# Edge-window set-up of the sorted-edge path in a four-layer GNN kernel: window starts, destination bases and lane masks

A Trainium2 kernel in Tile, reviewed for correctness before it was run.

## The reference

~~~python
import numpy as np
import jax
import jax.numpy as jnp
def _softmax(x, axis=-1):
    return jax.nn.softmax(x, axis=axis)
def _gelu(x):
    return jax.nn.gelu(x, approximate=True)
def _silu(x):
    return jax.nn.silu(x)
def _sigmoid(x):
    return jax.nn.sigmoid(x)
def _layernorm(x, axis=-1, eps=1e-05):
    m = jnp.mean(x, axis=axis, keepdims=True)
    v = jnp.var(x, axis=axis, keepdims=True)
    return (x - m) / jnp.sqrt(v + eps)
def _scatter_add(tgt, idx, src, axis=0):
    return tgt.at[idx].add(src)
def _segment_sum(src, seg, n):
    return jax.ops.segment_sum(src, seg, n)
kernel_name = 'mk_gnn_preln_d1_gnn_r8_e49cb8'
def setup_inputs(seed: int=0):
    np.random.seed(seed)
    _w = jnp.asarray
    def _rec_inputs():
        import jax
        import jax.numpy as jnp
        _gk = jax.random.key(seed)
        x = -0.0003713 + 1 * jax.random.normal(jax.random.fold_in(_gk, 1), (6250, 256), jnp.float32)
        src = jax.random.randint(jax.random.fold_in(_gk, 2), (100000,), 0, 6250, jnp.int32)
        dst = jax.random.randint(jax.random.fold_in(_gk, 3), (100000,), 0, 6250, jnp.int32)
        _o = jnp.argsort(dst, stable=True)
        src = src[_o]
        dst = dst[_o]
        return (x, src, dst)
    x, src, dst = _rec_inputs()
    def _L0_gnn_setup():
        import jax, jax.numpy as jnp
        import numpy as np
        N = 6250
        E = 100000
        C = 256
        NOUT = 64
        NL = 4
        def _glorot(key, shape):
            fan_in, fan_out = (shape[-2], shape[-1])
            lim = np.sqrt(6.0 / (fan_in + fan_out)).astype(np.float32)
            return jax.random.uniform(key, shape, jnp.float32, -lim, lim)
        key = jax.random.key(seed)
        ks = jax.random.split(key, 16)
        inp = {'x': jax.random.normal(ks[0], (N, C), jnp.float32), 'src': jax.random.randint(ks[1], (E,), 0, N, jnp.int32), 'dst': jax.random.randint(ks[2], (E,), 0, N, jnp.int32), 'W1s': _glorot(ks[3], (NL - 1, C, C)), 'b1s': jax.random.normal(ks[4], (NL - 1, C), jnp.float32) * 0.01, 'W2s': _glorot(ks[5], (NL - 1, C, C)), 'b2s': jax.random.normal(ks[6], (NL - 1, C), jnp.float32) * 0.01, 'W3s': _glorot(ks[7], (NL - 1, C, C)), 'b3s': jax.random.normal(ks[8], (NL - 1, C), jnp.float32) * 0.01, 'cW1': _glorot(ks[9], (C, C)), 'cb1': jax.random.normal(ks[10], (C,), jnp.float32) * 0.01, 'cW2': _glorot(ks[11], (C, NOUT)), 'cb2': jax.random.normal(ks[12], (NOUT,), jnp.float32) * 0.01, 'cW3': _glorot(ks[13], (NOUT, C)), 'cb3': jax.random.normal(ks[14], (C,), jnp.float32) * 0.01}
        return inp
    _L0_gnn_all = _L0_gnn_setup()
    _L0_gnn_in = {k: v for k, v in _L0_gnn_all.items() if k in ('W1s', 'b1s', 'W2s', 'b2s', 'W3s', 'b3s', 'cW1', 'cb1', 'cW2', 'cb2', 'cW3', 'cb3')}
    del _L0_gnn_all
    return {'x': x, 'src': src, 'dst': dst, 'L0_gnn_W1s': _L0_gnn_in['W1s'], 'L0_gnn_b1s': _L0_gnn_in['b1s'], 'L0_gnn_W2s': _L0_gnn_in['W2s'], 'L0_gnn_b2s': _L0_gnn_in['b2s'], 'L0_gnn_W3s': _L0_gnn_in['W3s'], 'L0_gnn_b3s': _L0_gnn_in['b3s'], 'L0_gnn_cW1': _L0_gnn_in['cW1'], 'L0_gnn_cb1': _L0_gnn_in['cb1'], 'L0_gnn_cW2': _L0_gnn_in['cW2'], 'L0_gnn_cb2': _L0_gnn_in['cb2'], 'L0_gnn_cW3': _L0_gnn_in['cW3'], 'L0_gnn_cb3': _L0_gnn_in['cb3']}
def reference(x, src, dst, L0_gnn_W1s, L0_gnn_b1s, L0_gnn_W2s, L0_gnn_b2s, L0_gnn_W3s, L0_gnn_b3s, L0_gnn_cW1, L0_gnn_cb1, L0_gnn_cW2, L0_gnn_cb2, L0_gnn_cW3, L0_gnn_cb3):
    import jax
    import jax.numpy as jnp
    def _L0_gnn_ref(x, src, dst, W1s, b1s, W2s, b2s, W3s, b3s, cW1, cb1, cW2, cb2, cW3, cb3):
        import jax, jax.numpy as jnp
        import numpy as np
        N = 6250
        E = 100000
        C = 256
        NOUT = 64
        NL = 4
        def _glorot(key, shape):
            fan_in, fan_out = (shape[-2], shape[-1])
            lim = np.sqrt(6.0 / (fan_in + fan_out)).astype(np.float32)
            return jax.random.uniform(key, shape, jnp.float32, -lim, lim)
        def agg(h):
            return jax.ops.segment_sum(h[src], dst, num_segments=N)
        for l in range(NL - 1):
            h = x + agg(x)
            h = jax.nn.relu(h @ W1s[l] + b1s[l])
            h = jax.nn.relu(h @ W2s[l] + b2s[l])
            x = h @ W3s[l] + b3s[l]
        h = x + agg(x)
        h = jax.nn.relu(h @ cW1 + cb1)
        h = jax.nn.relu(h @ cW2 + cb2)
        return h @ cW3 + cb3
    h = jnp.maximum(_layernorm(x, axis=-1), 0.0)
    x = x + _L0_gnn_ref(h, src, dst, L0_gnn_W1s, L0_gnn_b1s, L0_gnn_W2s, L0_gnn_b2s, L0_gnn_W3s, L0_gnn_b3s, L0_gnn_cW1, L0_gnn_cb1, L0_gnn_cW2, L0_gnn_cb2, L0_gnn_cW3, L0_gnn_cb3)
    return x
_drawn_inputs = setup_inputs
def setup_inputs(seed=0):
    import zlib
    import numpy as np
    out = dict(_drawn_inputs(seed))
    spreads = {}
    factors = {'x': 36.531,
     'L0_gnn_b1s': 64.0,
     'L0_gnn_b2s': 39.015,
     'L0_gnn_b3s': 29.823,
     'L0_gnn_cb1': 200.0,
     'L0_gnn_cb2': 200.0,
     'L0_gnn_cb3': 200.0}
    for name, (base, spread) in spreads.items():
        noise = np.random.default_rng([zlib.crc32(name.encode()), seed]).standard_normal(out[name].shape)
        drawn = base * np.exp(spread * noise) if base else spread * noise
        out[name] = jnp.asarray(drawn.astype(out[name].dtype))
    for name, factor in factors.items():
        out[name] = (out[name] * factor).astype(out[name].dtype)
    return out
~~~

## The kernel before

This version gave wrong values:

~~~text
output 0 (6250, 256): relative error 1.804e-01 (under 2e-2 is asked for); farthest at (6246, 8): 36528.40234375 for 6054.705078125
~~~

~~~python
from contextlib import ExitStack
import concourse.bass as bass
import concourse.tile as tile
from concourse import mybir
from concourse.masks import make_identity
from concourse._compat import with_exitstack
F32 = mybir.dt.float32
I32 = mybir.dt.int32
U8 = mybir.dt.uint8
F32R = mybir.dt.float32r
AF = mybir.ActivationFunctionType
OP = mybir.AluOpType
PSUM = bass.MemoryType.PSUM
DRAM = bass.MemoryType.DRAM
P = 128
@with_exitstack
def any_edges(
    ctx: ExitStack,
    tc: tile.TileContext,
    x: bass.AP,
    src: bass.AP,
    dst: bass.AP,
    W1s: bass.AP,
    b1s: bass.AP,
    W2s: bass.AP,
    b2s: bass.AP,
    W3s: bass.AP,
    b3s: bass.AP,
    cW1: bass.AP,
    cb1: bass.AP,
    cW2: bass.AP,
    cb2: bass.AP,
    cW3: bass.AP,
    cb3: bass.AP,
    out: bass.AP,
):
    nc = tc.nc
    N, C = x.shape
    (E,) = src.shape
    NLAYER = W1s.shape[0]
    NOUT = cW2.shape[1]
    EPS = 1e-5
    KC = C // P
    NT = -(-N // P)
    LAST = N - (NT - 1) * P
    EC = -(-E // P)
    NB = NT + 1
    NTILE = (E + NT * (P - 1)) // P
    GR = 16
    NSLOT = -(-(NTILE + 1) // GR) * GR
    AHEAD = 8
    GN = 4
    groups = [(t, min(GN, NT - t)) for t in range(0, NT, GN)]
    const = ctx.enter_context(tc.tile_pool(name="const", bufs=1))
    dram = ctx.enter_context(tc.tile_pool(name="dram", bufs=1, space=DRAM))
    ident = const.tile([P, P], F32, name="ident")
    make_identity(nc, ident)
    iota_lo = const.tile([P, P], F32, name="iota_lo")
    nc.gpsimd.iota(iota_lo, pattern=[[1, P]], base=0, channel_multiplier=0,
                   allow_small_or_imprecise_dtypes=True)
    eps = const.tile([P, 1], F32, name="eps")
    nc.vector.memset(eps, EPS)
    zrow = const.tile([1, C], F32, name="zrow")
    nc.vector.memset(zrow, 0.0)
    acc = const.tile([P, NT * C], F32, name="acc")
    idx = const.tile([P, NSLOT], I32, name="idx")
    lo = const.tile([P, NSLOT], F32, name="lo")
    off = const.tile([1, NSLOT], I32, name="off")
    slots = dram.tile([P * NSLOT, 1], I32, name="slots")
    tables = [dram.tile([N + 1, C], F32, name=f"table{l}") for l in range(NLAYER + 1)]
    for tb in tables:
        nc.scalar.dma_start(out=tb[N:N + 1, :], in_=zrow)
    def rows_io(ap, t0, n, sb, load):
        whole = n if t0 + n < NT or LAST == P else n - 1
        if whole:
            d = ap[t0 * P:(t0 + whole) * P, :].rearrange("(t p) c -> p t c", p=P)
            s = sb[:, :whole, :]
            nc.sync.dma_start(out=s if load else d, in_=d if load else s)
        if whole < n:
            d = ap[(t0 + whole) * P:N, :]
            s = sb[:LAST, whole, :]
            nc.sync.dma_start(out=s if load else d, in_=d if load else s)
    def load_x(pool, t0, n):
        xt = pool.tile([P, GN, C], F32, name="xt", bufs=3)
        if t0 + n == NT and LAST < P:
            nc.vector.memset(xt[:, n - 1, :], 0.0)
        rows_io(x, t0, n, xt, True)
        return xt
    acc3 = acc.rearrange("p (t c) -> p t c", c=C)
    def norm_relu(pool):
        for t0, n in groups:
            xt = load_x(pool, t0, n)
            for i in range(n):
                stats = pool.tile([P, nc.vector.BN_STATS_DIM], F32, name="stats")
                nc.vector.bn_stats(stats, xt[:, i, :])
                mv = pool.tile([P, nc.vector.BN_AGGR_DIM], F32, name="mv")
                nc.vector.bn_aggr(mv, stats)
                std = pool.tile([P, 1], F32, name="std")
                nc.scalar.activation(std, mv[:, 1:2], AF.Sqrt, bias=eps)
                rstd = pool.tile([P, 1], F32, name="rstd")
                nc.vector.reciprocal(rstd, std)
                h = pool.tile([P, C], F32, name="h")
                nc.vector.tensor_scalar(h, xt[:, i, :], mv[:, 0:1], rstd[:, 0:1],
                                        op0=OP.subtract, op1=OP.mult)
                nc.scalar.activation(acc3[:, t0 + i, :], h, AF.Relu)
            rows_io(tables[0], t0, n, acc3[:, t0:t0 + n, :], False)
    with tc.tile_pool(name="prep", bufs=1) as prep, tc.tile_pool(
        name="norm", bufs=2
    ) as norm, tc.tile_pool(
        name="prep_ps", bufs=2, space=PSUM
    ) as pps, tc.tile_pool(name="prep_ps1", bufs=1, space=PSUM) as pps1:
        fill = prep.tile([P, NSLOT], I32, name="fill")
        nc.vector.memset(fill, N * P)
        nc.sync.dma_start(
            out=slots.rearrange("(p t) one -> p (t one)", p=P), in_=fill
        )
        full, rest = divmod(E, EC)
        dst_i = prep.tile([P, EC], I32, name="dst_i")
        nc.vector.memset(dst_i, NT * P)
        src_i = prep.tile([P, EC], I32, name="src_i")
        nc.vector.memset(src_i, N)
        for a, e in ((dst_i, dst), (src_i, src)):
            nc.sync.dma_start(
                out=a[:full, :], in_=e[0:full * EC].rearrange("(p c) -> p c", c=EC)
            )
            if rest:
                nc.sync.dma_start(
                    out=a[full:full + 1, :rest],
                    in_=e[full * EC:E].rearrange("(p c) -> p c", p=1),
                )
        hi_i = prep.tile([P, EC], I32, name="hi_i")
        nc.vector.tensor_scalar(hi_i, dst_i, 7, None, op0=OP.arith_shift_right)
        hi = prep.tile([P, EC], F32, name="hi")
        nc.vector.tensor_copy(hi, hi_i)
        lo_i = prep.tile([P, EC], I32, name="lo_i")
        nc.vector.tensor_scalar(lo_i, dst_i, P - 1, None, op0=OP.bitwise_and)
        packed = prep.tile([P, EC], I32, name="packed")
        nc.vector.tensor_scalar(packed, src_i, 7, None, op0=OP.logical_shift_left)
        nc.vector.tensor_tensor(packed, packed, lo_i, OP.bitwise_or)
        ones = prep.tile([P, P], F32, name="ones")
        nc.vector.memset(ones, 1.0)
        ones_row = prep.tile([P, EC], F32, name="ones_row")
        nc.vector.memset(ones_row, 1.0)
        before_i = prep.tile([P, P], I32, name="before_i")
        nc.gpsimd.iota(before_i, pattern=[[1, P]], base=0, channel_multiplier=-1)
        before = prep.tile([P, P], F32, name="before")
        nc.vector.tensor_scalar(before, before_i, 0.0, None, op0=OP.is_gt)
        iota_t = prep.tile([P, NSLOT], F32, name="iota_t")
        nc.gpsimd.iota(iota_t, pattern=[[1, NSLOT]], base=0, channel_multiplier=0,
                       allow_small_or_imprecise_dtypes=True)
        eq = prep.tile([P, NB, EC], U8, name="eq")
        cnt = prep.tile([P, NB], F32, name="cnt")
        for b in range(NB):
            nc.vector.tensor_scalar(eq[:, b, :], hi, float(b), None, op0=OP.is_equal,
                                    op1=OP.add, accum_out=cnt[:, b:b + 1])
        tot = pps1.tile([P, NB], F32, name="tot")
        nc.tensor.matmul(tot, ones, cnt, start=True, stop=True)
        tiles_i = prep.tile([P, NB], I32, name="tiles_i")
        nc.vector.tensor_scalar(tiles_i, tot, float(P - 1), None, op0=OP.add)
        nc.vector.tensor_scalar(tiles_i, tiles_i, 7, None, op0=OP.arith_shift_right)
        tiles = prep.tile([P, NB], F32, name="tiles")
        nc.vector.tensor_copy(tiles, tiles_i)
        ends = prep.tile([P, NB], F32, name="ends")
        nc.vector.tensor_tensor_scan(ends, ones_row[:, :NB], tiles, 0.0, op0=OP.mult, op1=OP.add)
        base = prep.tile([P, NB], F32, name="base")
        nc.vector.tensor_sub(base, ends, tiles)
        nc.vector.tensor_scalar(base, base, float(P), -1.0, op0=OP.mult, op1=OP.add)
        prior = pps1.tile([P, NB], F32, name="prior")
        nc.tensor.matmul(prior, before, cnt, start=True, stop=True)
        nc.vector.tensor_add(base, base, prior)
        tot_t = pps1.tile([P, 1], F32, name="tot_t")
        nc.tensor.matmul(tot_t[:NB], cnt, ones[:, :1], start=True, stop=True)
        tt_i = prep.tile([P, 1], I32, name="tt_i")
        nc.vector.tensor_scalar(tt_i[:NB], tot_t[:NB], float(P - 1), None, op0=OP.add)
        nc.vector.tensor_scalar(tt_i[:NB], tt_i[:NB], 7, None, op0=OP.arith_shift_right)
        tt = prep.tile([P, 1], F32, name="tt")
        nc.vector.tensor_copy(tt[:NB], tt_i[:NB])
        start_t = pps1.tile([P, 1], F32, name="tot_t")
        nc.tensor.matmul(start_t[:NB], before[:NB, :NB], tt[:NB], start=True, stop=True)
        first = prep.tile([P, 1], F32, name="first")
        nc.vector.tensor_copy(first[:NB], start_t[:NB])
        begun = prep.tile([P, NSLOT], F32, name="begun")
        nc.vector.tensor_scalar(begun[:NT], iota_t[:NT], first[:NT, 0:1], None, op0=OP.is_ge)
        for s in range(0, NSLOT, 512):
            w = min(512, NSLOT - s)
            row = pps1.tile([1, 512], F32, name="row")
            nc.tensor.matmul(row[:, :w], ones[:NT, :1], begun[:NT, s:s + w], start=True, stop=True)
            nc.vector.tensor_scalar(off[:, s:s + w], row[:, :w], -1.0, float(C),
                                    op0=OP.add, op1=OP.mult)
        rank = prep.tile([P, EC], F32, name="rank")
        nc.vector.memset(rank, 0.0)
        for b in range(NB):
            run = pps.tile([P, EC], F32, name="run")
            nc.vector.tensor_tensor_scan(run, ones_row, eq[:, b, :], base[:, b:b + 1],
                                         op0=OP.mult, op1=OP.add)
            nc.vector.copy_predicated(rank, eq[:, b, :], run)
        slot = prep.tile([P, EC], I32, name="slot")
        nc.vector.tensor_copy(slot, rank)
        lane = prep.tile([P, EC], I32, name="lane")
        nc.vector.tensor_scalar(lane, slot, P - 1, None, op0=OP.bitwise_and)
        nc.vector.tensor_scalar(slot, slot, 7, None, op0=OP.arith_shift_right)
        addr = prep.tile([P, EC], I32, name="addr")
        nc.vector.scalar_tensor_tensor(addr, lane, float(NSLOT), slot, op0=OP.mult, op1=OP.add)
        scatters = []
        for c in range(EC):
            st = nc.gpsimd.indirect_dma_start(
                out=slots[:, :],
                out_offset=bass.IndirectOffsetOnAxis(ap=addr[:, c:c + 1], axis=0),
                in_=packed[:, c:c + 1],
                in_offset=None,
            )
            tc.declare_no_dep(st.ins, group="scatter", reason="each edge has a slot of its own")
            tc.add_to_no_dep_group("scatter", st.ins)
            scatters.append(st.ins)
        norm_relu(norm)
        held = prep.tile([P, NSLOT], I32, name="held")
        ld = nc.sync.dma_start(out=held, in_=slots.rearrange("(p t) one -> p (t one)", p=P))
        for st in scatters:
            tc.add_manual_dep(
                ld.ins, st.name,
                mybir.DependencyInfo(mybir.DependencyClass.Sync, mybir.DependencyReason.DATA),
                reason="the scatters don't wait for each other",
            )
        nc.vector.tensor_scalar(idx, held, 7, None, op0=OP.arith_shift_right)
        held_lo = prep.tile([P, NSLOT], I32, name="held_lo")
        nc.vector.tensor_scalar(held_lo, held, P - 1, None, op0=OP.bitwise_and)
        nc.vector.tensor_copy(lo, held_lo)
    wpool = ctx.enter_context(tc.tile_pool(name="weights", bufs=1))
    def load_w(name, ap):
        k = ap.shape[0] // P
        w = wpool.tile([P, k, ap.shape[1]], F32, name=name)
        nc.scalar.dma_start(out=w, in_=ap.rearrange("(k p) n -> p k n", p=P))
        return w
    def load_b(name, ap):
        n = ap.shape[0]
        p = min(n, P)
        t = wpool.tile([p, n // p], F32, name=name)
        with nc.allow_non_contiguous_dma(reason="a bias, by partition"):
            nc.scalar.dma_start(out=t, in_=ap.rearrange("(k p) -> p k", p=p))
        return t
    def load_bcast(name, ap):
        t = wpool.tile([P, C], F32, name=name)
        nc.scalar.dma_start(out=t, in_=bass.AP(tensor=ap.tensor, offset=ap.offset,
                                               ap=[[0, P], [1, C]]))
        return t
    layers = []
    for l in range(NLAYER):
        layers.append((
            load_w(f"w1_{l}", W1s[l]), load_b(f"b1_{l}", b1s[l]),
            load_w(f"w2_{l}", W2s[l]), load_b(f"b2_{l}", b2s[l]),
            load_w(f"w3_{l}", W3s[l]), load_bcast(f"b3_{l}", b3s[l]),
        ))
    cw3 = wpool.tile([NOUT, C], F32, name="cw3")
    nc.scalar.dma_start(out=cw3, in_=cW3)
    head = (load_w("cw1", cW1), load_b("cb1", cb1), load_w("cw2", cW2), load_b("cb2", cb2),
            cw3, load_bcast("cb3", cb3))
    work = ctx.enter_context(tc.tile_pool(name="work", bufs=2))
    gath = ctx.enter_context(tc.tile_pool(name="gath", bufs=24))
    hots = ctx.enter_context(tc.tile_pool(name="hots", bufs=AHEAD + 4))
    ps_e = ctx.enter_context(tc.tile_pool(name="ps_e", bufs=3, space=PSUM))
    ps_m = ctx.enter_context(tc.tile_pool(name="ps_m", bufs=5, space=PSUM))
    def aggregate(table):
        rows, hot, at = {}, {}, {}
        def ready(j):
            rows[j] = gath.tile([P, C], F32, name="rows")
            nc.gpsimd.indirect_dma_start(
                out=rows[j], out_offset=None, in_=table[:, :],
                in_offset=bass.IndirectOffsetOnAxis(ap=idx[:, j:j + 1], axis=0),
            )
            hot[j] = hots.tile([P, P], F32, name="hot")
            nc.vector.tensor_scalar(hot[j], iota_lo, lo[:, j:j + 1], None, op0=OP.is_equal)
        with tc.manual_schedule(engines={mybir.EngineType.DVE}):
            for j in range(AHEAD):
                ready(j)
            for j in range(NTILE):
                if j % GR == 0:
                    _, at = nc.values_load_multi_w_load_instructions(
                        off[0:1, j:j + GR], engines=[mybir.EngineType.DVE],
                        min_val=0, max_val=(NT - 1) * C,
                    )
                if j + AHEAD < NTILE:
                    ready(j + AHEAD)
                sums = ps_e.tile([P, C], F32, name="sums")
                nc.tensor.matmul(sums, hot.pop(j), rows.pop(j), start=True, stop=True)
                dest = acc[:, bass.ds(at[j % GR], C)]
                nc.vector.tensor_tensor(dest, dest, sums, OP.add)
    def dense(hin, k, w, b, m, width, name):
        mc = -(-m // P)
        mp = min(m, P)
        ht = work.tile([P, KC, GN * P], F32, name=name)
        for i in range(mc):
            ps = ps_m.tile([P, GN * P], F32, name="ps")
            for c in range(k):
                nc.tensor.matmul(ps[:mp, :width], w[:, c, i * P:i * P + mp], hin[:, c, :width],
                                 start=(c == 0), stop=(c == k - 1))
            nc.scalar.activation(ht[:mp, i, :width], ps[:mp, :width], AF.Relu, bias=b[:mp, i:i + 1])
        return ht
    def mlp(weights, mid, table):
        w1, b1, w2, b2, w3, b3 = weights
        for t0, n in groups:
            width = n * P
            ht = work.tile([P, KC, GN * P], F32, name="ht")
            for c in range(KC):
                ps = ps_m.tile([P, GN * P], F32, name="ps")
                for i in range(n):
                    nc.tensor.transpose(ps[:, i * P:(i + 1) * P],
                                        acc3[:, t0 + i, c * P:(c + 1) * P], ident)
                nc.vector.tensor_copy(ht[:, c, :width], ps[:, :width])
            h1 = dense(ht, KC, w1, b1, C, width, "h1")
            h2 = dense(h1, KC, w2, b2, mid, width, "h2")
            if table is None:
                xt = load_x(work, t0, n)
                nc.gpsimd.tensor_tensor(xt[:, :n, :], xt[:, :n, :],
                                        b3[:, None, :].to_broadcast([P, n, C]), OP.add)
                o = work.tile([P, GN, C], F32, name="o")
            for i in range(0, n, 2):
                m = min(2, n - i)
                ps = ps_m.tile([P, 2, C], F32, name="ps")
                for q in range(m):
                    cols = slice((i + q) * P, (i + q + 1) * P)
                    if table is None:
                        nc.tensor.matmul(ps[:, q, :], h2[:mid, 0, cols], w3, start=True, stop=True)
                    else:
                        for c in range(KC):
                            nc.tensor.matmul(ps[:, q, :], h2[:, c, cols], w3[:, c, :],
                                             start=(c == 0), stop=(c == KC - 1))
                if table is None:
                    nc.vector.tensor_tensor(o[:, i:i + m, :], ps[:, :m, :], xt[:, i:i + m, :], OP.add)
                else:
                    nc.vector.tensor_tensor(acc3[:, t0 + i:t0 + i + m, :], ps[:, :m, :],
                                            b3[:, None, :].to_broadcast([P, m, C]), OP.add)
            if table is None:
                rows_io(out, t0, n, o, False)
            else:
                rows_io(table, t0, n, acc3[:, t0:t0 + n, :], False)
    for l in range(NLAYER):
        aggregate(tables[l])
        mlp(layers[l], C, tables[l + 1])
    aggregate(tables[NLAYER])
    mlp(head, NOUT, None)
@with_exitstack
def sorted_edges(
    ctx: ExitStack,
    tc: tile.TileContext,
    starts: bass.AP,
    bases: bass.AP,
    T: int,
    x: bass.AP,
    src: bass.AP,
    dst: bass.AP,
    W1s: bass.AP,
    b1s: bass.AP,
    W2s: bass.AP,
    b2s: bass.AP,
    W3s: bass.AP,
    b3s: bass.AP,
    cW1: bass.AP,
    cb1: bass.AP,
    cW2: bass.AP,
    cb2: bass.AP,
    cW3: bass.AP,
    cb3: bass.AP,
    out: bass.AP,
):
    nc = tc.nc
    N, C = x.shape
    (E,) = src.shape
    NLAYER = W1s.shape[0]
    NOUT = cW2.shape[1]
    EPS = 1e-5
    KC = C // P
    NT = -(-N // P)
    LAST = N - (NT - 1) * P
    GN = 4
    groups = [(t, min(GN, NT - t)) for t in range(0, NT, GN)]
    NQ = starts.shape[1]
    PW = NT // NQ * T
    const = ctx.enter_context(tc.tile_pool(name="const", bufs=1))
    dram = ctx.enter_context(tc.tile_pool(name="dram", bufs=1, space=DRAM))
    work = ctx.enter_context(tc.tile_pool(name="work", bufs=2))
    gath = ctx.enter_context(tc.tile_pool(name="gath", bufs=16))
    ps_e = ctx.enter_context(tc.tile_pool(name="ps_e", bufs=2, space=PSUM))
    ps_t = ctx.enter_context(tc.tile_pool(name="ps_t", bufs=2, space=PSUM))
    ps_m = ctx.enter_context(tc.tile_pool(name="ps_m", bufs=3, space=PSUM))
    ident = const.tile([P, P], F32, name="ident")
    make_identity(nc, ident)
    cols = const.tile([P, P], F32, name="cols")
    nc.gpsimd.iota(cols, pattern=[[1, P]], base=0, channel_multiplier=0,
                   allow_small_or_imprecise_dtypes=True)
    eps = const.tile([P, 1], F32, name="eps")
    nc.vector.memset(eps, EPS)
    acc = const.tile([P, NT, C], F32, name="acc")
    idx = const.tile([P, NT * T], I32, name="idx")
    rel = const.tile([P, NT * T], F32, name="rel")
    tables = [dram.tile([N, C], F32, name=f"table{l}") for l in range(NLAYER + 1)]
    def rows_io(ap, t0, n, sb, load):
        whole = n if t0 + n < NT or LAST == P else n - 1
        if whole:
            d = ap[t0 * P:(t0 + whole) * P, :].rearrange("(t p) c -> p t c", p=P)
            s = sb[:, :whole, :]
            nc.sync.dma_start(out=s if load else d, in_=d if load else s)
        if whole < n:
            d = ap[(t0 + whole) * P:N, :]
            s = sb[:LAST, whole, :]
            nc.sync.dma_start(out=s if load else d, in_=d if load else s)
    def load_x(t0, n):
        xt = work.tile([P, GN, C], F32, name="xt", bufs=3)
        if t0 + n == NT and LAST < P:
            nc.vector.memset(xt[:, n - 1, :], 0.0)
        rows_io(x, t0, n, xt, True)
        return xt
    def windows():
        wd = work.tile([P, NQ, P], I32, name="wd", bufs=1)
        ws = work.tile([P, NQ, P], I32, name="ws", bufs=1)
        for q in range(NQ):
            for w, e in ((wd, dst), (ws, src)):
                nc.gpsimd.indirect_dma_start(
                    out=w[:PW, q, :], out_offset=None, in_=e.rearrange("(o e) -> o e", o=1),
                    in_offset=bass.IndirectOffsetOnAxis(ap=starts[:PW, q:q + 1], axis=1),
                )
        fd = work.tile([P, NQ, P], F32, name="fd", bufs=1)
        fs = work.tile([P, NQ, P], F32, name="fs", bufs=1)
        for q in range(NQ):
            nc.vector.tensor_copy(fd[:PW, q, :], wd[:PW, q, :])
            nc.vector.tensor_scalar(fd[:PW, q, :], fd[:PW, q, :], bases[:PW, q:q + 1], None,
                                    op0=OP.subtract)
            nc.vector.tensor_copy(fs[:PW, q, :], ws[:PW, q, :])
        for f, o in ((fd, rel), (fs, idx)):
            for q0 in range(0, NQ, 4):
                n = min(4, NQ - q0)
                ps = ps_t.tile([P, 512], F32, name="pt")
                for q in range(n):
                    nc.tensor.transpose(ps[:, q * PW:(q + 1) * PW], f[:PW, q0 + q, :],
                                        ident[:PW, :PW])
                nc.vector.tensor_copy(o[:, q0 * PW:(q0 + n) * PW], ps[:, :n * PW])
    def norm_relu():
        for t0, n in groups:
            xt = load_x(t0, n)
            mv = work.tile([P, GN, nc.vector.BN_AGGR_DIM], F32, name="mv")
            for i in range(n):
                stats = work.tile([P, nc.vector.BN_STATS_DIM], F32, name="stats")
                nc.vector.bn_stats(stats, xt[:, i, :])
                nc.vector.bn_aggr(mv[:, i, :], stats)
            std = work.tile([P, GN], F32, name="std")
            nc.scalar.activation(std[:, :n], mv[:, :n, 1], AF.Sqrt, bias=eps)
            rstd = work.tile([P, GN], F32, name="rstd")
            nc.vector.reciprocal(rstd[:, :n], std[:, :n])
            for i in range(n):
                h = work.tile([P, C], F32, name="h", bufs=4)
                nc.vector.tensor_scalar(h, xt[:, i, :], mv[:, i, 0:1], rstd[:, i:i + 1],
                                        op0=OP.subtract, op1=OP.mult)
                nc.scalar.activation(acc[:, t0 + i, :], h, AF.Relu)
            rows_io(tables[0], t0, n, acc[:, t0:t0 + n, :], False)
    def load_w(name, ap, pool=const, **kw):
        k = ap.shape[0] // P
        w = pool.tile([P, k, ap.shape[1]], F32, name=name, **kw)
        nc.scalar.dma_start(out=w, in_=ap.rearrange("(k p) n -> p k n", p=P))
        return w
    def load_b(name, ap, pool=const, **kw):
        n = ap.shape[0]
        p = min(n, P)
        t = pool.tile([p, n // p], F32, name=name, **kw)
        with nc.allow_non_contiguous_dma(reason="a bias, by partition"):
            nc.scalar.dma_start(out=t, in_=ap.rearrange("(k p) -> p k", p=p))
        return t
    def fused(name, w3_ap, b3_ap, w1_ap):
        w3 = load_w("w3", w3_ap, work)
        w1 = load_w("w1n", w1_ap, work)
        b3 = load_b("b3", b3_ap, work)
        w3t = work.tile([P, KC, C], F32, name="w3t")
        for k in range(KC):
            ps = ps_t.tile([P, 512], F32, name="pt")
            for i in range(KC):
                nc.tensor.transpose(ps[:, i * P:(i + 1) * P], w3[:, i, k * P:(k + 1) * P], ident)
            nc.vector.tensor_copy(w3t[:, k, :], ps[:, :C])
        b3b = work.tile([P, KC, P], F32, name="b3b")
        nc.vector.tensor_copy(b3b, b3[:, :, None].to_broadcast([P, KC, P]))
        w = const.tile([P, KC, C], F32, name=f"w31_{name}")
        row = const.tile([P, C], F32, name=f"row_{name}")
        for i in range(KC + 1):
            ps = ps_t.tile([P, 512], F32, name="pt")
            for k in range(KC):
                left = w3t[:, k, i * P:(i + 1) * P] if i < KC else b3b[:, k, :]
                nc.tensor.matmul(ps[:, :C], left, w1[:, k, :], start=(k == 0), stop=(k == KC - 1))
            nc.vector.tensor_copy(w[:, i, :] if i < KC else row, ps[:, :C])
        return w, row
    def dense(hin, k, w, b, m, width, name):
        mc = -(-m // P)
        mp = min(m, P)
        ht = work.tile([P, KC, GN * P], F32, name=name)
        for i in range(mc):
            ps = ps_m.tile([P, GN * P], F32, name="ps")
            for c in range(k):
                nc.tensor.matmul(ps[:mp, :width], w[:, c, i * P:i * P + mp], hin[:, c, :width],
                                 start=(c == 0), stop=(c == k - 1))
            nc.scalar.activation(ht[:mp, i, :width], ps[:mp, :width], AF.Relu, bias=b[:mp, i:i + 1])
        return ht
    def sum_tiles(b, table, sums, after):
        for k in range(0, T, 2):
            j = b * T + k
            rows = gath.tile([P, 2, C], F32, name="rows")
            for q in range(2):
                nc.gpsimd.indirect_dma_start(
                    out=rows[:, q, :], out_offset=None, in_=table[:, :],
                    in_offset=bass.IndirectOffsetOnAxis(ap=idx[:, j + q:j + q + 1], axis=0),
                )
            hot = work.tile([P, 2, P], F32R, name="hot", bufs=4)
            nc.vector.tensor_tensor(hot, cols[:, None, :].to_broadcast([P, 2, P]),
                                    rel[:, j:j + 2, None].to_broadcast([P, 2, P]), OP.is_equal)
            hi = work.tile([P, 2, C], F32R, name="hi", bufs=4)
            nc.scalar.copy(hi, rows)
            lo = work.tile([P, 2, C], F32R, name="lo", bufs=4)
            nc.vector.tensor_tensor(lo, rows, hi, OP.subtract)
            for q in range(2):
                for part in (hi, lo):
                    nc.tensor.matmul(sums, hot[:, q, :], part[:, q, :],
                                     start=(k + q == 0 and part is hi),
                                     stop=(k + q == T - 1 and part is lo))
            if k == 2:
                after()
    def layer(l, table, nxt, w1, b1, w2, b2, mid, w3, row):
        waiting = []
        def after():
            while waiting:
                waiting.pop(0)()
        def rest(t0, n, pt):
            width = n * P
            h1 = work.tile([P, KC, GN * P], F32, name="h1")
            for c in range(KC):
                if w1 is None:
                    nc.scalar.activation(h1[:, c, :width], pt[c][:, :width], AF.Relu,
                                         bias=b1[:, c:c + 1])
                else:
                    nc.scalar.copy(h1[:, c, :width], pt[c][:, :width])
            if w1 is not None:
                h1 = dense(h1, KC, w1, b1, C, width, "h1b")
            h2 = dense(h1, KC, w2, b2, mid, width, "h2")
            if nxt is None:
                xt = load_x(t0, n)
                nc.vector.tensor_tensor(xt[:, :n, :], xt[:, :n, :],
                                        row[:, None, :].to_broadcast([P, n, C]), OP.add)
                o = work.tile([P, GN, C], F32, name="o")
            for i in range(0, n, 2):
                m = min(2, n - i)
                ps = ps_m.tile([P, 2, C], F32, name="ps")
                for q in range(m):
                    at = slice((i + q) * P, (i + q + 1) * P)
                    if nxt is None:
                        nc.tensor.matmul(ps[:, q, :], h2[:mid, 0, at], w3, start=True, stop=True)
                    else:
                        for c in range(KC):
                            nc.tensor.matmul(ps[:, q, :], h2[:, c, at], w3[:, c, :],
                                             start=(c == 0), stop=(c == KC - 1))
                if nxt is None:
                    nc.vector.tensor_tensor(o[:, i:i + m, :], ps[:, :m, :], xt[:, i:i + m, :], OP.add)
                else:
                    nc.vector.tensor_tensor(acc[:, t0 + i:t0 + i + m, :], ps[:, :m, :],
                                            row[:, None, :].to_broadcast([P, m, C]), OP.add)
            if nxt is None:
                rows_io(out, t0, n, o, False)
            else:
                rows_io(nxt, t0, n, acc[:, t0:t0 + n, :], False)
        def own(b, i, sums, pt):
            u = work.tile([P, C], F32, name="u")
            nc.vector.tensor_tensor(u, sums, acc[:, b, :], OP.add)
            for c in range(KC):
                nc.tensor.transpose(pt[c][:, i * P:(i + 1) * P], u[:, c * P:(c + 1) * P], ident)
        for t0, n in groups:
            pt = [ps_t.tile([P, GN * P], F32, name="pt") for _ in range(KC)]
            for i in range(n):
                sums = ps_e.tile([P, C], F32, name="sums")
                sum_tiles(t0 + i, table, sums, after)
                waiting.append(lambda b=t0 + i, i=i, sums=sums, pt=pt: own(b, i, sums, pt))
            waiting.append(lambda t0=t0, n=n, pt=pt: rest(t0, n, pt))
        after()
    with tc.manual_schedule():
        windows()
        norm_relu()
        w1 = load_w("w1_0", W1s[0])
        b1 = [load_b(f"b1_{l}", b1s[l]) for l in range(NLAYER)] + [load_b("cb1", cb1)]
        w2 = [load_w(f"w2_{l}", W2s[l]) for l in range(NLAYER)] + [load_w("cw2", cW2)]
        b2 = [load_b(f"b2_{l}", b2s[l]) for l in range(NLAYER)] + [load_b("cb2", cb2)]
        w3 = [fused(f"{l}", W3s[l], b3s[l], W1s[l + 1] if l + 1 < NLAYER else cW1)
              for l in range(NLAYER)]
        cw3 = const.tile([NOUT, C], F32, name="cw3")
        nc.scalar.dma_start(out=cw3, in_=cW3)
        cb3r = const.tile([P, C], F32, name="cb3r")
        nc.scalar.dma_start(out=cb3r, in_=bass.AP(tensor=cb3.tensor, offset=cb3.offset,
                                                  ap=[[0, P], [1, C]]))
        for l in range(NLAYER):
            layer(l, tables[l], tables[l + 1], w1 if l == 0 else None, b1[l], w2[l], b2[l], C,
                  *w3[l])
        layer(NLAYER, tables[NLAYER], None, None, b1[NLAYER], w2[NLAYER], b2[NLAYER], NOUT,
              cw3, cb3r)
@with_exitstack
def kernel_body(
    ctx: ExitStack,
    tc: tile.TileContext,
    x: bass.AP,
    src: bass.AP,
    dst: bass.AP,
    W1s: bass.AP,
    b1s: bass.AP,
    W2s: bass.AP,
    b2s: bass.AP,
    W3s: bass.AP,
    b3s: bass.AP,
    cW1: bass.AP,
    cb1: bass.AP,
    cW2: bass.AP,
    cb2: bass.AP,
    cW3: bass.AP,
    cb3: bass.AP,
    out: bass.AP,
):
    nc = tc.nc
    N, C = x.shape
    (E,) = src.shape
    NT = -(-N // P)
    T = 18
    NQ = 7
    BQ = NT // NQ
    PW = BQ * T
    EC = -(-E // P)
    EB = -(-E // P)
    assert NT == NQ * BQ and PW <= P and NT < P
    keep = ctx.enter_context(tc.tile_pool(name="keep", bufs=1))
    starts = keep.tile([P, NQ], I32, name="starts")
    bases = keep.tile([P, NQ], F32, name="bases")
    good = keep.tile([1, 1], I32, name="good")
    with tc.tile_pool(name="look", bufs=1) as look, tc.tile_pool(
        name="look_ps", bufs=1, space=PSUM
    ) as pps:
        FAR = 1 << 20
        run = look.tile([P, EC + 1], I32, name="run")
        nc.vector.memset(run, FAR)
        firsts_i = look.tile([1, EB], I32, name="firsts_i")
        with nc.allow_non_contiguous_dma(reason="each tile's first destination"):
            nc.sync.dma_start(out=firsts_i, in_=bass.AP(tensor=dst.tensor, offset=dst.offset,
                                                        ap=[[0, 1], [P, EB]]))
        full = (E - 1) // EC
        nc.sync.dma_start(out=run[:full, :], in_=bass.AP(tensor=dst.tensor, offset=dst.offset,
                                                         ap=[[EC, full], [1, EC + 1]]))
        nc.sync.dma_start(out=run[full:full + 1, :E - full * EC],
                          in_=dst[full * EC:E].rearrange("(o e) -> o e", o=1))
        ident = look.tile([P, P], F32, name="ident")
        make_identity(nc, ident)
        ones = look.tile([P, P], F32, name="ones")
        nc.vector.memset(ones, 1.0)
        firsts = look.tile([1, EB], F32, name="firsts")
        nc.vector.tensor_copy(firsts, firsts_i)
        low_i = look.tile([P, 1], I32, name="low_i")
        nc.gpsimd.iota(low_i, pattern=[[0, 1]], base=0, channel_multiplier=P)
        low = look.tile([P, 1], F32, name="low")
        nc.vector.tensor_copy(low, low_i)
        NS = NT + 1
        half = look.tile([P, 2], F32, name="half")
        junk = look.tile([P, EB], F32, name="junk")
        for h in range(2):
            e0, e1 = h * (EB // 2), EB // 2 if h == 0 else EB
            ps = pps.tile([P, 512], F32, name=f"ps{h}")
            nc.tensor.matmul(ps[:NS, :e1 - e0], ones[0:1, :NS], firsts[:, e0:e1],
                             start=True, stop=True)
            nc.vector.tensor_scalar(junk[:NS, e0:e1], ps[:NS, :e1 - e0], low[:NS, 0:1], None,
                                    op0=OP.is_lt, op1=OP.add, accum_out=half[:NS, h:h + 1])
        at = look.tile([P, 1], F32, name="at")
        nc.vector.tensor_tensor(at[:NS], half[:NS, 0:1], half[:NS, 1:2], OP.add)
        nc.vector.tensor_scalar(at[:NS], at[:NS], -1.0, float(P), op0=OP.add, op1=OP.mult)
        nc.vector.tensor_scalar(at[:NS], at[:NS], 0.0, float(E - P), op0=OP.max, op1=OP.min)
        at_i = look.tile([P, 1], I32, name="at_i")
        nc.vector.tensor_copy(at_i[:NS], at[:NS])
        near_i = look.tile([P, P], I32, name="near_i")
        nc.gpsimd.indirect_dma_start(
            out=near_i[:NS, :], out_offset=None, in_=dst.rearrange("(o e) -> o e", o=1),
            in_offset=bass.IndirectOffsetOnAxis(ap=at_i[:NS, 0:1], axis=1),
        )
        near = look.tile([P, P], F32, name="near")
        nc.vector.tensor_copy(near[:NS], near_i[:NS])
        less = look.tile([P, 1], F32, name="less")
        nc.vector.tensor_scalar(junk[:NS, :P], near[:NS], low[:NS, 0:1], None,
                                op0=OP.is_lt, op1=OP.add, accum_out=less[:NS])
        nc.vector.tensor_tensor(at[:NS], at[:NS], less[:NS], OP.add)
        wrong = look.tile([P, 2], F32, name="wrong")
        nc.vector.memset(wrong, 0.0)
        runf = look.tile([P, EC + 1], F32, name="runf")
        nc.vector.tensor_copy(runf, run)
        down = look.tile([P, EC], F32, name="down")
        nc.vector.tensor_tensor(down, runf[:, 1:EC + 1], runf[:, :EC], OP.is_lt)
        nc.vector.tensor_reduce(wrong[:, 0:1], down, axis=mybir.AxisListType.X, op=OP.max)
        step = look.tile([P, NT], F32, name="step")
        nc.vector.tensor_tensor(step[:NS], ident[:NS, 1:NS], ident[:NS, :NT], OP.subtract)
        size = pps.tile([P, 1], F32, name="size")
        nc.tensor.matmul(size[:NT], step[:NS, :], at[:NS], start=True, stop=True)
        nc.vector.tensor_scalar(wrong[:NT, 1:2], size[:NT], float(T * P), None, op0=OP.is_gt)
        bad = pps.tile([1, 2], F32, name="bad")
        nc.tensor.matmul(bad, ones[:, 0:1], wrong, start=True, stop=True)
        total = look.tile([1, 1], F32, name="total")
        nc.vector.tensor_reduce(total, bad, axis=mybir.AxisListType.X, op=OP.add)
        nc.vector.tensor_scalar(good, total, 0.0, None, op0=OP.is_equal)
        sel_i = look.tile([P, PW], I32, name="sel_i")
        nc.gpsimd.iota(sel_i, pattern=[[1, PW]], base=0, channel_multiplier=-T)
        col_i = look.tile([P, NQ], I32, name="col_i")
        nc.gpsimd.iota(col_i, pattern=[[-BQ, NQ]], base=0, channel_multiplier=1)
        sel = look.tile([P, NQ, PW], F32, name="sel")
        own = look.tile([P, NQ], F32, name="own")
        own2 = look.tile([P, NQ], F32, name="own2")
        nc.vector.tensor_scalar(own, col_i, 0.0, None, op0=OP.is_ge)
        nc.vector.tensor_scalar(own2, col_i, float(BQ - 1), None, op0=OP.is_le)
        nc.vector.tensor_tensor(own, own, own2, OP.mult)
        some = look.tile([P, PW], F32, name="some")
        ps = pps.tile([P, 2, NQ], F32, name="spread")
        both = look.tile([P, 2, NQ], F32, name="both")
        for q in range(NQ):
            lo_p = -q * BQ * T
            nc.vector.tensor_scalar(sel[:, q, :], sel_i, float(lo_p), None, op0=OP.is_ge)
            nc.vector.tensor_scalar(some, sel_i, float(lo_p + T - 1), None, op0=OP.is_le)
            nc.vector.tensor_tensor(sel[:, q, :], sel[:, q, :], some, OP.mult)
            nc.vector.tensor_tensor(both[:NT, 0, q:q + 1], own[:NT, q:q + 1], at[:NT], OP.mult)
            nc.vector.tensor_tensor(both[:NT, 1, q:q + 1], own[:NT, q:q + 1], low[:NT], OP.mult)
            nc.tensor.matmul(ps[:PW, :, q], sel[:NT, q, :], both[:NT, :, q], start=True, stop=True)
        spread = look.tile([P, 2, NQ], F32, name="spread_s")
        nc.vector.tensor_copy(spread[:PW], ps[:PW])
        nc.vector.tensor_copy(bases[:PW], spread[:PW, 1, :])
        part_i = look.tile([P, NQ], I32, name="part_i")
        nc.gpsimd.iota(part_i, pattern=[[BQ * P * T, NQ]], base=0, channel_multiplier=P)
        part = look.tile([P, NQ], F32, name="part")
        nc.vector.tensor_copy(part, part_i)
        nc.vector.scalar_tensor_tensor(part[:PW], bases[:PW], float(-T), part[:PW],
                                       op0=OP.mult, op1=OP.add)
        nc.vector.tensor_tensor(part[:PW], part[:PW], spread[:PW, 0, :], OP.add)
        nc.vector.tensor_scalar(starts[:PW], part[:PW], float(E - P), None, op0=OP.min)
        sorted_ok = nc.values_load(good[0:1, 0:1], min_val=0, max_val=1)
    rest = (x, src, dst, W1s, b1s, W2s, b2s, W3s, b3s, cW1, cb1, cW2, cb2, cW3, cb3, out)
    with tc.If(sorted_ok == 1) as branch:
        sorted_edges(tc, starts, bases, T, *rest)
    with branch.Else():
        any_edges(tc, *rest)
_INS = ['x', 'src', 'dst', 'L0_gnn_W1s', 'L0_gnn_b1s', 'L0_gnn_W2s', 'L0_gnn_b2s', 'L0_gnn_W3s',
        'L0_gnn_b3s', 'L0_gnn_cW1', 'L0_gnn_cb1', 'L0_gnn_cW2', 'L0_gnn_cb2', 'L0_gnn_cW3',
        'L0_gnn_cb3']
_OUT = ((6250, 256), 'float32')
def kernel(**inputs):
    import numpy as _np
    import concourse.bacc as _bacc
    from concourse.bass_utils import run_bass_kernel_spmd as _run
    nc = _bacc.Bacc("TRN2", target_bir_lowering=False, num_devices=1)
    arrays, args = {}, []
    for name in _INS:
        a = _np.ascontiguousarray(inputs[name])
        arrays[f"in_{name}_dram"] = a
        args.append(nc.dram_tensor(f"in_{name}_dram", a.shape, mybir.dt.from_np(a.dtype), kind="ExternalInput").ap())
    shape, dtype = _OUT
    args.append(nc.dram_tensor("out_0_dram", shape, mybir.dt.from_np(_np.dtype(dtype)), kind="ExternalOutput").ap())
    with tile.TileContext(nc) as tc:
        kernel_body(tc, *args)
    r = _run(nc, [arrays], core_ids=[0])
    return r.results[0]["out_0_dram"]
~~~

## The change

The sorted path gives each 128-node block 18 windows of 128 edges, and a window that would run past the last edge is pulled back to start at `E - P`. This version records in `skips` how far each window was pulled back and gives the leading lanes of such a window a relative destination of -1, so that they match no one-hot column. To make a multiplicative mask work, `bases` is lowered by one so that a valid lane holds its offset plus one. The one is taken off again when the transposed windows leave PSUM.

~~~diff
--- before.py
+++ after.py
@@ -343,8 +343,9 @@
     ctx: ExitStack,
     tc: tile.TileContext,
     starts: bass.AP,
     bases: bass.AP,
+    skips: bass.AP,
     T: int,
     x: bass.AP,
     src: bass.AP,
     dst: bass.AP,
@@ -423,17 +424,20 @@
         for q in range(NQ):
             nc.vector.tensor_copy(fd[:PW, q, :], wd[:PW, q, :])
             nc.vector.tensor_scalar(fd[:PW, q, :], fd[:PW, q, :], bases[:PW, q:q + 1], None,
                                     op0=OP.subtract)
+            nc.vector.scalar_tensor_tensor(fd[:PW, q, :], cols[:PW], skips[:PW, q:q + 1],
+                                           fd[:PW, q, :], op0=OP.is_ge, op1=OP.mult)
             nc.vector.tensor_copy(fs[:PW, q, :], ws[:PW, q, :])
         for f, o in ((fd, rel), (fs, idx)):
             for q0 in range(0, NQ, 4):
                 n = min(4, NQ - q0)
                 ps = ps_t.tile([P, 512], F32, name="pt")
                 for q in range(n):
                     nc.tensor.transpose(ps[:, q * PW:(q + 1) * PW], f[:PW, q0 + q, :],
                                         ident[:PW, :PW])
-                nc.vector.tensor_copy(o[:, q0 * PW:(q0 + n) * PW], ps[:, :n * PW])
+                nc.vector.tensor_scalar(o[:, q0 * PW:(q0 + n) * PW], ps[:, :n * PW],
+                                        -1.0 if o is rel else 0.0, None, op0=OP.add)
     def norm_relu():
         for t0, n in groups:
             xt = load_x(t0, n)
             mv = work.tile([P, GN, nc.vector.BN_AGGR_DIM], F32, name="mv")
@@ -626,8 +630,9 @@
     assert NT == NQ * BQ and PW <= P and NT < P
     keep = ctx.enter_context(tc.tile_pool(name="keep", bufs=1))
     starts = keep.tile([P, NQ], I32, name="starts")
     bases = keep.tile([P, NQ], F32, name="bases")
+    skips = keep.tile([P, NQ], F32, name="skips")
     good = keep.tile([1, 1], I32, name="good")
     with tc.tile_pool(name="look", bufs=1) as look, tc.tile_pool(
         name="look_ps", bufs=1, space=PSUM
     ) as pps:
@@ -727,13 +732,16 @@
         nc.vector.tensor_copy(part, part_i)
         nc.vector.scalar_tensor_tensor(part[:PW], bases[:PW], float(-T), part[:PW],
                                        op0=OP.mult, op1=OP.add)
         nc.vector.tensor_tensor(part[:PW], part[:PW], spread[:PW, 0, :], OP.add)
-        nc.vector.tensor_scalar(starts[:PW], part[:PW], float(E - P), None, op0=OP.min)
+        nc.vector.tensor_scalar(spread[:PW, 0, :], part[:PW], float(E - P), None, op0=OP.min)
+        nc.vector.tensor_copy(starts[:PW], spread[:PW, 0, :])
+        nc.vector.tensor_tensor(skips[:PW], part[:PW], spread[:PW, 0, :], OP.subtract)
+        nc.vector.tensor_scalar(bases[:PW], bases[:PW], -1.0, None, op0=OP.add)
         sorted_ok = nc.values_load(good[0:1, 0:1], min_val=0, max_val=1)
     rest = (x, src, dst, W1s, b1s, W2s, b2s, W3s, b3s, cW1, cb1, cW2, cb2, cW3, cb3, out)
     with tc.If(sorted_ok == 1) as branch:
-        sorted_edges(tc, starts, bases, T, *rest)
+        sorted_edges(tc, starts, bases, skips, T, *rest)
     with branch.Else():
         any_edges(tc, *rest)
 _INS = ['x', 'src', 'dst', 'L0_gnn_W1s', 'L0_gnn_b1s', 'L0_gnn_W2s', 'L0_gnn_b2s', 'L0_gnn_W3s',
         'L0_gnn_b3s', 'L0_gnn_cW1', 'L0_gnn_cb1', 'L0_gnn_cW2', 'L0_gnn_cb2', 'L0_gnn_cW3',
~~~

## The check

The check is the build for the chip, then a run in the instruction-level simulator with its race detector on. The run must end, and the outputs must be finite and agree with the reference within bounds. The ways it can end:

A. it passes
B. a data race: two accesses to the same memory (SBUF, PSUM or DRAM) that nothing orders, a PSUM bank conflict among them
C. a semaphore race: a wait that different increments can meet, or an increment or clear that is not ordered with a wait and can change what the wait sees
D. deadlock or hang: instructions wait on each other for ever, whether the build finds the cycle, the simulator stops, or the run times out
E. NaN or inf turns up in an output or on the way
F. wrong values: finite, but they differ from the reference by more than the check allows
G. a read of memory that was never written or still holds another tile's data, or an access out of bounds
H. the build refuses the kernel: no space, an operand or instruction that the hardware rules do not allow, or a check of the builder such as low-precision accumulation
I. the chip stops the program with an error

## The review, before the run

**What the old failure says.** The last block starts near edge 98304, and `E - P` is 99872. Windows k = 13 to 17 (99968 and up) were all pulled back to 99872, so the last 128 edges were summed about five extra times. They feed about 8 nodes, which includes row 6246. An error of about 5x on 8 of 6250 rows gives 5·sqrt(8/6250) ≈ 0.18, the reported relative error. The observed ratio of 36528 to 6054 is also about 6. Nothing else needs to be wrong to explain the old result.

**Mask arithmetic.**
- `part` is `at[b] + 128·(p mod 18)`. `spread[:, 0, :]` becomes `min(part, E-P)`, and `skips` is their difference.
- Lane i of a window is edge `start + i`, which is wanted when i ≥ skip. `cols` holds 0..127 on every partition, so `cols is_ge skips` is the right test.
- For k = 13, a skip of 96 keeps edges 99968..99999. Window k = 12 ends at 99967, so there is no gap and no overlap.
- For k ≥ 14 the skip is at least 128 and every lane is masked.
- Unmasked lanes hold `dst - (low - 1)`, and the PSUM exit adds -1, giving `dst - low`. Masked lanes give ±0 - 1 = -1, which equals no entry of `cols`.
- Lanes of the next block give 128 or more and still match nothing.
- Every value is an integer below 2^24, so fp32 is exact.

**Order of updates in the look-up section.** `bases` must still be `low` when `part` uses it with `float(-T)`. The `-1.0` update comes after that read in program order, and Tile tracks the write after the read. `spread[:PW, 0, :]` is overwritten only after it was added into `part`. `spread[:PW, 1, :]` was already copied to `bases`. All of these run on VectorE.

**The index path.** `idx` leaves PSUM through `tensor_scalar(..., 0.0, op0=OP.add)` into I32. An fp32 PSUM source with an I32 output is the form already used for `off`. `-1.0 if o is rel else 0.0` compares the same Python objects that the loop tuple holds, so `idx` is not shifted. Masked lanes keep a valid node index, so the gathers stay in bounds.

**Initialisation.** `skips[:PW]`, `bases[:PW]` and `starts[:PW]` are written for all seven columns, and `windows()` reads only `[:PW]`. `cols` is written in full ahead of `tc.manual_schedule()` in the code, and Tile makes its readers wait for that write. `wd` and `ws` are filled for `:PW` by gathers whose starts are at most `E-P`. The 4 × 126 = 504 transpose columns fit the 512-column PSUM tile.

**Operand rules.** The new `scalar_tensor_tensor` has SBUF operands that all start at partition 0, one fp32 `[PW, 1]` scalar, and an output exactly equal to its second input. The `part` update already has that in-place shape.

**Ordering and deadlock.** No DMA is added and no rotating tile is added. The new VectorE instruction stands right after the existing subtract on `fd`, whose slot is a single buffer taken by one tile. `skips` crosses into the `tc.If` just as `starts` and `bases` do. PSUM stays at 2 + 2 + 3 banks.

**Space, the place of least trust.** The sorted branch is nearly full. Counting with 32-byte padding:

| Pool | Bytes per partition |
|---|---|
| `const` | about 78.6 kB |
| `work` | about 100.7 kB |
| `gath` | 32768 |
| `keep` | 128, including the new tile |

The total is about 212.1 kB. The Trainium skill's SBUF page puts usable space at about 208 KiB, or 212992 bytes. `skips` adds 32 bytes and several hundred remain. The earlier version built with the same pools.

**Other numerics.** The hi/lo F32R split keeps the aggregation close to fp32. The W3·W1 fusion is algebraically exact and unchanged. Block sizes average 2048 against a limit of 2304, so the sorted branch is taken.

Chances: A 92%, B 1%, C 0.5%, D 0.5%, E 0.5%, F 3%, G 0.5%, H 1.5%, I 0.5%.

Forecast: A

## The result

The version passed the check. It also gave the right result on a Trainium2 chip.

## Why

**What the two runs decide.** The earlier version built, ended and gave finite values, but its relative error was 1.804e-01, farthest at row 6246. The diff touches only window set-up, and `any_edges` is unchanged. Since the result changed, the sorted branch must be the one these inputs take. The pulled-back windows of the last block account for the old error.

`NT` is 49, and block 48 holds nodes 6144 to 6249. At about 16 edges per node it starts near edge 98304. `E - P` is 99872, so roughly windows 13 to 17 were all clamped there, and the last 128 edges were added about five extra times. The old value at the worst point is 36528 / 6054 ≈ 6.03 times the right one, which fits. Blocks before it average 2048 edges, so their last windows start well short of 99872 and get a skip of 0.

**The mask.** `op0=OP.is_ge, op1=OP.mult` compares lane numbers in `cols` with `skips`, then multiplies. A rejected lane becomes 0, and 0 must not mean "node 0 of the block". The two halves of the change prevent that: `bases` is lowered by one, so a kept lane holds offset plus one, and the PSUM exit adds `-1.0`, so a rejected lane becomes -1. No entry of `cols` equals -1. With the mask alone and no offset of one, every rejected edge would have been added to the block's first row (not run).

**The order of updates to `bases`.** `part` uses `bases[:PW], float(-T)` to remove 18·128·b and leave 128·(p mod 18). The line `nc.vector.tensor_scalar(bases[:PW], bases[:PW], -1.0, None, op0=OP.add)` stands after that use. Both are VectorE instructions on a tracked tile, so the read comes first. Moved above it, the subtraction would have advanced every start by 18 edges before the clamp and lost the first 18 edges of every block (not run).

**The reuse of `spread`.** `spread[:PW, 0, :]` is overwritten with `min(part, E-P)` only after it was added into `part`, and column 1 was copied to `bases` earlier. `skips` is `part` minus that clamped value, while `part` is still unclamped. Had the clamp been written into `part` itself, every skip would be 0 and the old result would return (not run).

**The shared exit.** One line writes both `rel` and `idx`, and `-1.0 if o is rel else 0.0` keeps the offset away from the gather indices. A `-1.0` for both would have gathered the row before each source, and row -1 for source 0 (not run).

**Exactness and bounds.** All values are integers below 2^24, so the fp32 subtract, compare and multiply are exact, and so is the write to I32. Masked lanes still carry real source numbers, so their gathers stay in bounds.

**Space.** `skips` adds 32 padded bytes. Counted from the code, the sorted branch needs about 212128 bytes of the about 208 KiB that the Trainium skill's SBUF page calls usable, and the build accepted it.

**Not settled.** No run shows the skips themselves, so the exact number of clamped windows is an estimate. `any_edges` was not exercised by these inputs. No run shows a block over 2304 edges or clamped windows in more than one block.

## On a chip

A simulator pass alone leaves open how the chip itself behaves. For these inputs the version also gave the right result on a Trainium2 chip, so no fault showed there; faults that depend on the timing of another run, other edge lists and the unsorted branch stay open.

## The review in hindsight

The review was right. The step that decided it was explaining the old failure by size as well as by place: about five extra copies of the last edges, "The observed ratio of 36528 to 6054 is also about 6", and 5·sqrt(8/6250) ≈ 0.18 against the reported 0.1804. That left little room for a second fault of that size and turned the question into whether the mask removes exactly those copies. The window-by-window check (k = 13 keeps edges 99968..99999, k ≥ 14 keeps none) then answered it.

One looseness: the window numbers treat the start "near edge 98304" as exact. The real start depends on the drawn edges, so the skip of 96 is illustrative. The conclusion does not rest on it, because the test that the lane number is at least the skip counts each edge of the block once for any start, as long as the block fits its 18 windows.

The review inferred that the sorted branch is taken from average block size. A firmer argument was available once the result was known: `any_edges` did not change, yet the output did.

## What to carry to other kernels

When fixed-size windows are clamped to the end of an array, the clamped windows can overlap other windows; check that each element is counted once by working the last block out with numbers. When lanes are masked by multiplication, ask what zero means downstream: if zero is a valid index, masked lanes need another value; one way is to offset the values before the mask and restore them after it, on that path only. When a change edits a tile in place, list every earlier formula that needs the old value and confirm that each stands before the edit.
